# A change to a kernel

A Trainium2 kernel in raw Bass. Each change is traced through the code before it is run; then its result is given, and at the end why.

## The inputs

From the reference program:

~~~python
kernel_name = 'mk_decoder_preln_d4_seqx_r8_e8f1c8'
~~~

The reference program's inputs, by name, type and shape:

~~~text
x: float32 [4, 512, 128]
ctx_1024: float32 [4, 32, 128]
L0_attn_W_kv: float32 [128, 32]
L0_attn_g_kv: float32 [32]
L0_attn_W_kdec: float32 [32, 128]
L0_attn_W_vdec: float32 [32, 128]
L0_attn_W_q: float32 [128, 64]
L0_attn_W_qdec: float32 [64, 128]
L0_attn_W_krope: float32 [128, 512]
L0_attn_W_qrope: float32 [64, 512]
L0_attn_W_o: float32 [128, 128]
L0_xattn_Wq: float32 [128, 128]
L0_xattn_bq: float32 [128]
L0_xattn_Wk: float32 [128, 128]
L0_xattn_bk: float32 [128]
L0_xattn_Wv: float32 [128, 128]
L0_xattn_bv: float32 [128]
L0_xattn_Wo: float32 [128, 128]
L0_xattn_bo: float32 [128]
L0_ffn_rms_weight: float32 [128]
L0_ffn_gate_w: float32 [8, 128]
L0_ffn_w1: float32 [8, 448, 128]
L0_ffn_w2: float32 [8, 128, 448]
L0_ffn_w3: float32 [8, 448, 128]
L1_attn_Wq: float32 [128, 128]
L1_attn_Wk: float32 [128, 128]
L1_attn_Wv: float32 [128, 128]
L1_attn_Wo: float32 [128, 128]
L1_xattn_Wq: float32 [128, 128]
L1_xattn_bq: float32 [128]
L1_xattn_Wk: float32 [128, 128]
L1_xattn_bk: float32 [128]
L1_xattn_Wv: float32 [128, 128]
L1_xattn_bv: float32 [128]
L1_xattn_Wo: float32 [128, 128]
L1_xattn_bo: float32 [128]
L1_ffn_gate_w: float32 [128, 64]
L1_ffn_shared_gate_w: float32 [128, 1]
L1_ffn_shared_gate_up_w: float32 [128, 512]
L1_ffn_shared_down_w: float32 [256, 128]
L1_ffn_expert_gate_up_w: float32 [64, 128, 128]
L1_ffn_expert_down_w: float32 [64, 64, 128]
L2_attn_w_q: float32 [128, 128]
L2_attn_w_k: float32 [128, 128]
L2_attn_w_v: float32 [128, 128]
L2_attn_w_o: float32 [128, 128]
L2_attn_rel_emb: float32 [65, 8]
L2_ffn_gate_w: float32 [128, 8]
L2_ffn_gate_b: float32 [8]
L2_ffn_w1: float32 [8, 128, 512]
L2_ffn_b1: float32 [8, 512]
L2_ffn_w2: float32 [8, 512, 128]
L2_ffn_b2: float32 [8, 128]
L2_ffn_ws1: float32 [128, 512]
L2_ffn_bs1: float32 [512]
L2_ffn_ws2: float32 [512, 128]
L2_ffn_bs2: float32 [128]
L3_attn_wq: float32 [128, 64]
L3_attn_wk: float32 [128, 64]
L3_attn_wv: float32 [128, 64]
L3_attn_fcq_w: float32 [64, 1024]
L3_attn_fcq_b: float32 [1024]
L3_attn_fck_w: float32 [64, 1024]
L3_attn_fck_b: float32 [1024]
L3_attn_fcv_w: float32 [64, 1024]
L3_attn_fcv_b: float32 [1024]
L3_attn_fco_w: float32 [1024, 128]
L3_attn_fco_b: float32 [128]
L3_xattn_Wq: float32 [128, 128]
L3_xattn_bq: float32 [128]
L3_xattn_Wk: float32 [128, 128]
L3_xattn_bk: float32 [128]
L3_xattn_Wv: float32 [128, 128]
L3_xattn_bv: float32 [128]
L3_xattn_Wo: float32 [128, 128]
L3_xattn_bo: float32 [128]
L3_ffn_router_w: float32 [16, 128]
L3_ffn_bias: float32 [16]
L3_ffn_gate_w: float32 [16, 128, 128]
L3_ffn_up_w: float32 [16, 128, 128]
L3_ffn_down_w: float32 [16, 128, 128]
L3_ffn_sh_gate_w: float32 [128, 256]
L3_ffn_sh_up_w: float32 [128, 256]
L3_ffn_sh_down_w: float32 [256, 128]
~~~

## The kernel

This version passes the check below. Parts that the changes do not touch are left out, as marked.

~~~python
import numpy as np
import concourse.bass as bass
from concourse import mybir
from contextlib import ExitStack
F32 = mybir.dt.float32
BF16 = mybir.dt.bfloat16
F32R = mybir.dt.float32r
ALU = mybir.AluOpType
ACT = mybir.ActivationFunctionType
AX = mybir.AxisListType
B, S, D, H, M = 4, 512, 128, 16, 32
T = B * S
NC = 4
NEG = -1.0e30
class Pack:
    def __init__(self):
        self.at, self.n = {}, 0
# ... lines 18 to 90 left out
        for part in range(2):
# ... lines 92 to 155 left out
    E = a["L2_attn_rel_emb"]
# ... lines 157 to 165 left out
    b1 = np.concatenate([a["L2_ffn_b1"].reshape(32, 128), a["L2_ffn_bs1"].reshape(4, 128)], 0).T
# ... lines 167 to 199 left out
    up = np.concatenate([a["L2_ffn_w1"].transpose(1, 0, 2).reshape(128, 32, 128), a["L2_ffn_ws1"].reshape(128, 4, 128)], 1)
# ... lines 201 to 216 left out
    def __init__(self, sem, step=1):
        self.sem, self.step, self.n, self.at = sem, step, 0, {}
    def up(self, key):
        self.n += self.step
        assert self.at.get(key, self.n) == self.n, key
        self.at[key] = self.n
        return self.sem, self.step
# ... lines 224 to 235 left out
    def then_inc(self, sem, n):
        return self
class Eng:
    def __init__(self, e):
        self.e, self.seen = e, {}
    def wait_ge(self, sem, v):
        if self.e is not None and self.seen.get(sem.name, 0) < v:
            self.e.wait_ge(sem, v)
            self.seen[sem.name] = v
    def matmul(self, o, l, r, start=True, stop=True):
        return self.e.matmul(o, l, r, start=start, stop=stop) if self.e else Unwritten()
    def transpose(self, o, i, identity):
        n = i.shape[0]
        return self.e.transpose(o, i, identity[0:n, 0:n]) if self.e else Unwritten()
    def activation(self, o, i, f, bias=0.0, scale=1.0, accum=None):
        if not self.e:
            return Unwritten()
        if accum is None:
            return self.e.activation(o, i, f, bias=bias, scale=scale)
        return self.e.activation(o, i, f, bias=bias, scale=scale, accum_out=accum)
    def tt(self, o, a, b, op):
        return self.e.tensor_tensor(o, a, b, op) if self.e else Unwritten()
# ... lines 258 to 265 left out
    def copy(self, o, i):
        return self.e.tensor_copy(o, i) if self.e else Unwritten()
    def reduce(self, o, i, op, neg=False):
        return self.e.tensor_reduce(o, i, AX.X, op, negate=neg) if self.e else Unwritten()
# ... lines 270 to 283 left out
    def memset(self, o, v):
        return self.e.memset(o, v) if self.e else Unwritten()
    def max8(self, o, i):
        return self.e.max(o, i) if self.e else Unwritten()
    def match_replace(self, o, to_replace, values, imm):
        if not self.e:
            return Unwritten()
        return self.e.match_replace(out=o, in_to_replace=to_replace, in_values=values, imm_value=imm)
    def dma_start(self, o, i):
        return self.e.dma_start(o, i) if self.e else Unwritten()
# ... lines 294 to 296 left out
    def __init__(self, items):
        self.items, self.taken, self.of, self.before = items, [], {}, {}
    def take(self, key):
        n = len(self.taken)
        self.of[key] = self.items[n % len(self.items)]
        self.before[key] = self.taken[n - len(self.items)] if n >= len(self.items) else None
# ... lines 303 to 307 left out
    def __init__(self, items):
        super().__init__(items)
        self.last, self.out, self.turn, self.at = [None] * len(items), [False] * len(items), 0, {}
# ... lines 311 to 316 left out
        self.of[key], self.before[key], self.last[i], self.out[i] = self.items[i], self.last[i], key, True
# ... lines 318 to 322 left out
        for what, i in order:
# ... lines 324 to 327 left out
def view(ap, *dims):
    return bass.AP(ap.tensor, ap.offset, [list(ap.ap[0])] + [list(x) for x in dims])
def R(ap):
    return ap.bitcast(F32R)
def ch(c):
    return slice(c * 512, (c + 1) * 512)
def tile(c):
    return slice(c * 128, (c + 1) * 128)
class Stage:
    def __init__(self, tag):
        self.tag = tag
    def pe(self, e):
        pass
    def act(self, e):
        pass
    def dve(self, e):
        pass
    def pool(self, e):
        pass
    def sp(self, e):
        pass
class Kit:
    def __init__(self, nc, ins, ctx):
        self.nc, self.ins, self.ctx = nc, ins, ctx
# ... lines 352 to 354 left out
        self.xT = self.sb("xT_sb", T)
        self.lnT = self.sb("lnT_sb", T)
# ... lines 357 to 360 left out
        self.fw = self.sb("fw_sb", self.FN)
# ... lines 362 to 368 left out
        self.banks = ctx.enter_context(nc.psum_tensor("ps", [128, 8 * 512], F32))
        self.ps = [self.banks[:, ch(i)] for i in range(8)]
        self.areas = 0
        self.summed = self.event("summed")
        self.exped = self.event("exped")
        self.made_a = self.event("made_a")
        self.maxed = self.event("maxed")
        self.made_v = self.event("made_v")
        self.made_g = self.event("made_g")
        self.ended = self.event("ended")
        self.weights = [self.event(f"w{i}", 16) for i in range(4)]
        self.ffn = [self.event(f"f{i}", 16) for i in range(4)]
    def event(self, name, step=1):
        s = self.signals[name] = Signal(self.ctx.enter_context(self.nc.semaphore("s_" + name)), step)
        return s
    def sb(self, name, cols, dt=F32, rows=128):
        return self.ctx.enter_context(self.nc.sbuf_tensor(name, [rows, cols], dt))
    def dram(self, name, shape, dt=F32):
        return self.nc.dram_tensor("scr_" + name, shape, dt).ap()
    def cst(self, name):
        at, r, c = self.C.at[name]
        return self.wc[0:r, at:at + c]
    def wt(self, l, name, a=0, b=None):
        at, r, c = self.L[l].at[name]
        return self.wr[l % 2][0:r, at + a:at + (c if b is None else b)]
# ... lines 394 to 396 left out
        self.parts, self.np, self.nr = None, 0, parts
# ... lines 398 to 410 left out
    def skip(self, n):
        self.seg[0][1] = n
    def get(self, cols, rows=128):
# ... lines 414 to 418 left out
    def ring(self, n, cols, rows=128):
        return Slots([self.get(cols, rows) for _ in range(n)])
    def parting(self, n, cols):
        return Slots([self.part(cols) for _ in range(n)])
class Norm(Stage):
    def __init__(self, k, tag):
        super().__init__(tag)
        self.k = k
        A = Area(k)
        self.xc, self.sq, self.r = A.get(T), A.get(T), A.get(16)
    def pe(self, e):
        k, t = self.k, self.tag
        for c in range(NC):
            e.matmul(k.ps[c][:, :], k.cst("mean"), k.xT[:, ch(c)]).then_inc(*k.summed.up((t, "mean", c)))
        self.roots_pe(e)
    def roots_pe(self, e):
        k, t, sq = self.k, self.tag, self.sq
# ... lines 436 to 442 left out
                ins = e.matmul(k.ps[c][:, tile(i)], sq[:, tile(4 * c + i)], k.cst("id"))
# ... lines 444 to 472 left out
    def __init__(self, k, tag, hT, sq, r):
        Stage.__init__(self, tag)
        self.k, self.hT, self.sq, self.r = k, hT, sq, r
    def pe(self, e):
        self.roots_pe(e)
    def act(self, e):
        k, t = self.k, self.tag
        for c in range(NC):
            e.activation(self.sq[:, ch(c)], k.lnT[:, ch(c)], ACT.Square).then_inc(*k.made_a.up((t, "square", c)))
        self.roots_act(e, "eps6")
# ... lines 483 to 493 left out
        A = Area(k)
        self.kT, self.c4, self.Kb, self.Vb = A.get(128), A.get(512), A.get(2048), A.get(2048)
        self.Q, self.P, self.PT = A.ring(2, 512), A.ring(6, 512), A.ring(3, 512)
        self.O, self.st = A.ring(2, 512), A.ring(6, 64)
        ps = k.ps
        self.Sb, self.Tb, self.Ob, self.Mb = Slots([ps[0], ps[1]]), Slots([ps[2], ps[3]]), Slots([ps[4], ps[5]]), Slots([ps[6], ps[7]])
# ... lines 500 to 502 left out
        self.order = [("query", 0)]
# ... lines 504 to 545 left out
        for what, i in self.order:
# ... lines 547 to 559 left out
                    ins = e.transpose(self.Tb[i][:, tile(c)], self.P[i][:, tile(c)], k.cst("id"))
# ... lines 561 to 580 left out
        for what, i in self.order:
# ... lines 582 to 607 left out
        for what, i in self.order:
# ... lines 609 to 633 left out
        for what, i in self.order:
# ... lines 635 to 643 left out
        A = Area(k)
# ... lines 645 to 649 left out
        self.Mb = [k.ps[6], k.ps[7]]
# ... lines 651 to 654 left out
        Mb = self.Mb
# ... lines 656 to 664 left out
                ins = e.matmul(X[:, tile(a)], k.cst("ones")[0:1, :], k.wt(1, "xbv"), start=False)
# ... lines 666 to 768 left out
    def __init__(self, k, tag):
        super().__init__(tag)
        self.k = k
        A = Area(k)
        self.a = [A.get(512, rows=32) for _ in range(2)]
# ... lines 774 to 780 left out
            e.matmul(k.ps[2 + b % 2][:, :], k.ctxF[:, tile(b)], self.a[b % 2]).then_inc(*k.summed.up((t, "output", b)))
# ... lines 782 to 787 left out
    def dve(self, e):
        k, t = self.k, self.tag
        for b in range(B):
            e.wait_ge(*k.summed[t, "output", b])
            e.tt(k.xT[:, ch(b)], k.xT[:, ch(b)], k.ps[2 + b % 2][:, :], ALU.add).then_inc(*k.made_v.up((t, "output", b)))
# ... lines 793 to 800 left out
    def sp(self, e):
        for raw, (name, _) in zip(self.raw, self.tabs):
            e.dma_start(raw, self.k.ins[name]).then_inc(*self.picks.up("all" if name == self.tabs[-1][0] else name))
# ... lines 804 to 809 left out
    def __init__(self, k, tag, l, nJ, nR, by_query, causal, lag):
        super().__init__(tag)
        self.k, self.l, self.nJ, self.nR, self.by_query, self.causal, self.lag = k, l, nJ, nR, by_query, causal, lag
        self.order = []
        self.obias, self.rel = None, None
    def buffers(self, A):
        ps = self.k.ps
        self.Sb, self.Tb, self.Ob, self.Mb = Slots(ps[0:3]), Slots(ps[3:5]), Slots(ps[5:6]), Banks(ps[6:8])
# ... lines 818 to 820 left out
    shared = {"wide": "scaled", "output": "added"}
# ... lines 822 to 828 left out
        order, nJ, nR = self.order, self.nJ, self.nR
        LAG, PVLAG = self.lag
        batches = [(b, r, cb) for b in range(B) for r in range(nR) for cb in range(4)]
        bg, pend, pvq, n = [], [], [], [0]
        def step():
            for x in list(bg):
                if next(x, bg) is bg:
                    bg.remove(x)
# ... lines 837 to 909 left out
        k, t, W = self.k, self.tag, 128 // self.nJ
        self.begin_pe(e)
        for what, i in self.order:
# ... lines 913 to 924 left out
                    ins = e.transpose(self.Tb[i][:, tile(kt)], self.P[i][:, tile(kt)], k.cst("id"))
# ... lines 926 to 948 left out
                    ins = e.matmul(X[:, tile(c)], self.wide[:, tile(c)], k.cst("id"))
# ... lines 950 to 965 left out
        for what, i in self.order:
# ... lines 967 to 995 left out
        ins = e.activation(o, i, ACT.Copy) if made is k.made_a else e.copy(o, i)
# ... lines 997 to 1000 left out
        turns, W = 0, 128 // self.nJ
        before = None
        for what, i in self.order:
# ... lines 1004 to 1041 left out
        for what, i in self.order:
# ... lines 1043 to 1050 left out
        self.shared = self.shared | {"turn": "turn read", "sine": "sine read", "value": "value", "stack": "stack read", "near": "near",
                                     "weights": "weights", "near values": "near values", "near output": "near output"}
        A = Area(k, (k.fw, 0, k.FN), (k.wr[1], 2560, k.WR[1]), parts=11264)
# ... lines 1054 to 1130 left out
        if what in ("turn", "sine", "value", "stack", "near", "weights", "near values", "near output"):
            self.free(e, name)
            X = self.Mb[name]
        if what in ("turn", "sine"):
# ... lines 1135 to 1139 left out
                ins = e.matmul(X[:, tile(c)], k.cst("ones")[0:1, :], k.wt(2, "e0r"), start=False)
# ... lines 1141 to 1146 left out
        elif what in ("near", "weights", "near values", "near output"):
# ... lines 1148 to 1167 left out
        X = self.Mb["stack", i][:, :]
        ins = e.activation(o, X, ACT.Copy) if made is k.made_a else e.copy(o, X)
# ... lines 1170 to 1205 left out
        elif what in ("near", "weights", "near output"):
# ... lines 1207 to 1234 left out
        for what, i in self.order:
# ... lines 1236 to 1252 left out
        self.R, self.PS = A.get(512), A.ring(2, 512)
# ... lines 1254 to 1260 left out
        for what in ("weights", "near values", "near output"):
# ... lines 1262 to 1269 left out
        lo = 32 if qt == 0 else 0
# ... lines 1271 to 1317 left out
                ins = e.transpose(X[:, tile(c)], self.PS[i][:, tile(c)], k.cst("id"))
# ... lines 1319 to 1411 left out
class Turned(Stage):
# ... lines 1413 to 1595 left out
    def both_pe(self, e, u, v):
# ... lines 1597 to 1613 left out
        for n in range(max(len(terms) for _, terms, _, _, _ in work)):
            for X, terms, mask, key, old in work:
                if n < len(terms):
                    if n == 0 and old is not None:
                        e.wait_ge(*k.exped[old])
                    last = n == len(terms) - 1 and not self.causal
# ... lines 1620 to 1627 left out
    def fill_pe(self, e, u, X):
        k, (count, every) = self.k, self.fill
        if (u[2] * self.nP + u[3]) % every == 0:
            for _ in range(count):
                e.matmul(X[:, 0:512], k.idb[:, :], view(k.cmb[:, :], [0, 4], [1, 128]))
# ... lines 1633 to 1685 left out
    def dve(self, e):
# ... lines 1687 to 1689 left out
        for what, i in self.order:
            if what == "both":
# ... lines 1692 to 1695 left out
                M = self.M[b, g]
# ... lines 1697 to 1703 left out
            elif what == "low maxima":
                M, n = self.M[i], 8 * self.nP
                hi, lo = view(M[:, at:], [self.pitch, n]), view(M[:, at + 1:], [self.pitch, n])
# ... lines 1707 to 1751 left out
class Eights(Turned):
    shared = Turned.shared | {"maxima": "maxima"}
# ... lines 1754 to 1791 left out
    def stack_pe(self, e, i, parts):
# ... lines 1793 to 1796 left out
        for n, a in enumerate("qk"):
            hi, lo = parts[a]
# ... lines 1799 to 1822 left out
class Attention1(Eights):
    shared = Eights.shared | {"value": "value"}
# ... lines 1825 to 1899 left out
    def prepare_pool(self, e, what, i):
        k, t = self.k, self.tag
        if what == "rope":
            b, a = i
            o, hi, lo = self.f[i], self.HL[b, a, "hi"], self.HL[b, a, "lo"]
# ... lines 1905 to 1911 left out
class Attention0(Eights):
    shared = Eights.shared | {"kv": "kv", "norm": "norm", "query": "query", "content": "content", "value": "value"}
# ... lines 1914 to 2077 left out
    def prepare_pool(self, e, what, i):
        k, t = self.k, self.tag
        if what == "content":
            b, a = i
            hi, lo = self.CL[b, a, "hi"], self.CL[b, a, "lo"]
# ... lines 2083 to 2087 left out
        elif what == "rope":
            b, g, a = i
            o, hi, lo = self.f[i], self.HL[b, g, a, "hi"], self.HL[b, g, a, "lo"]
# ... lines 2091 to 2099 left out
class Attention3(Turned):
    shared = {"turned": "scaled", "output": "added", "narrow": "narrow", "bias": "bias", "maxima": "maxima", "queries": "queries",
# ... lines 2102 to 2279 left out
    def prepare_dve(self, e, what, i):
# ... lines 2281 to 2287 left out
        elif what in ("queries", "keys"):
            X, hi, lo = self.Mb[what, i], self.parts[what[0] + "h"], self.parts[what[0] + "l"]
# ... lines 2290 to 2312 left out
class Sparse(Stage):
    N = 32
    def __init__(self, k):
# ... lines 2316 to 2322 left out
        A, A1 = Area(k, parts=5 * T + 3 * 256), Area(k)
# ... lines 2324 to 2343 left out
    def bank(self, a):
        return self.k.ps[4 + a][:, 0:128]
    def weights(self, p, i):
        return self.k.fw[:, p * 384 + i * 128:p * 384 + i * 128 + 128]
# ... lines 2348 to 2406 left out
    def up_pe(self, e, p):
# ... lines 2408 to 2413 left out
    def down_pe(self, e, p):
        k, t = self.k, self.tag
        e.wait_ge(*k.made_v[t, "hidden", p])
        e.wait_ge(*k.made_v[t, "output parts", p - 1])
        e.matmul(self.bank(3), self.F[p % 3], self.weights(p, 2)).then_inc(*k.summed.up((t, "down", p)))
# ... lines 2419 to 2511 left out
    def begin_pool(self, e):
# ... lines 2513 to 2519 left out
        for i in range(8):
# ... lines 2521 to 2523 left out
            if i > 3:
                e.wait_ge(*k.summed[t, "shared down", i // 2 - 2])
            e.tt(f, self.SS[i % 2], self.SU[i % 2], ALU.mult).then_inc(*k.made_g.up((t, "half product", i)))
            e.wait_ge(*k.made_g[t, "half product", i])
            e.wait_ge(*k.made_g[t, "shared gate", NC - 1])
            e.tt(f, f, self.gate[:, ch(i // 2)], ALU.mult).then_inc(*k.made_g.up((t, "product", i)))
    def pool(self, e):
        k, t = self.k, self.tag
        self.begin_pool(e)
        for n in self.steps():
            if self.due(n - 2):
# ... lines 2535 to 2538 left out
                e.tt(self.ww[p % 4], g[:, 128 + 2 * p:130 + 2 * p], k.cst("either"), ALU.mult).then_inc(*k.made_g.up((t, "half weight", p)))
                e.wait_ge(*k.made_g[t, "half weight", p])
                e.tt(w, self.ww[p % 4][:, 0:1], self.ww[p % 4][:, 1:2], ALU.add).then_inc(*k.made_g.up((t, "weight", p)))
            if self.due(n):
                for name in ("none", "table", "weights"):
                    e.wait_ge(*self.stored[name])
# ... lines 2545 to 2547 left out
                e.gather(self.G[n % 4], self.tab, self.at[n % 4]).then_inc(*self.fetched[n % 4].up(n))
    def sp(self, e):
# ... lines 2550 to 2552 left out
        e.dma_start(self.code, bass.AP(code.tensor, 0, [[0, 128], [1, T]])).then_inc(*self.coded.up("in"))
        e.wait_ge(*k.made_g[t, "no token"])
        e.dma_start(self.tab[0:1, :], self.none).then_inc(*self.stored.up("none"))
        e.wait_ge(*k.made_a[t, "tokens", NC - 1])
        e.dma_start(rows(0, 128), view(r.rows, [192, 16], [1, 128])).then_inc(*self.stored.up("table"))
        e.wait_ge(*k.made_v[r.tag, "weights"])
        e.dma_start(rows(128, 64), view(r.rows[:, 128:], [192, 16], [1, 64])).then_inc(*self.stored.up("weights"))
        e.wait_ge(*k.made_a[t, "rows", NC - 1])
        e.dma_start(self.pos[:, :], self.places).then_inc(*self.stored.up("places"))
        e.wait_ge(*self.stored["places"])
        for p in range(self.N):
            if p > 1:
                e.wait_ge(*k.made_v[t, "matched", p - 2, 1])
            for h in range(2):
                e.dma_start(self.B[p % 2][64 * h:64 * h + 64, :], bass.AP(self.pos.tensor, (2 * p + h) * T, [[0, 64], [1, T]])
# ... lines 2568 to 2573 stand in the diff
        self.k, self.l, self.x, self.E, self.wT = k, l, x, E, wT
        self.Mb = [k.ps[6], k.ps[7]]
        self.steps = 0
        self.lg, self.w, self.sel = A1.get(16 * E), A1.get(16 * E), A1.get(16 * E)
        self.st = A1.get(32 + 128)
        self.gate = None
        self.bias = None
    def v3(self, s):
        return view(s, [self.E, 16], [1, self.E])
    def b3(self, s):
        return view(s, [1, 16], [0, self.E])
    def step(self, e, ins, key=None):
        k = self.k
        self.steps += 1
# ... lines 2588 to 2626 stand in the diff
        e.activation(self.w, self.w, ACT.Exp).then_inc(*k.exped.up((t, "w")))
    def act(self, e):
        self.exp_act(e)
    def shift_dve(self, e):
        self.step(e, e.reduce(self.st[:, 0:16], self.v3(self.lg), ALU.max))
        self.step(e, e.tt(self.v3(self.w), self.v3(self.lg), self.b3(self.st[:, 0:16]), ALU.subtract), (self.tag, "shifted"))
    def rank_dve(self, e, o, v, E, kk, t1, t2):
# ... lines 2634 to 2641 left out
    def norm_dve(self, e, key=None):
        st = self.st
        self.step(e, e.tt(self.w, self.w, self.sel, ALU.mult))
        self.step(e, e.reduce(st[:, 16:32], self.v3(self.w), ALU.add))
        self.step(e, e.reciprocal(st[:, 16:32], st[:, 16:32]))
        self.step(e, e.tt(self.v3(self.w), self.v3(self.w), self.b3(st[:, 16:32]), ALU.mult), key)
    def store_sp(self, e, scr, sem, rows):
        k, t = self.k, self.tag
# ... lines 2650 to 2671 stand in the diff
    def __init__(self, k, A1, rows):
        super().__init__(k, "route1", 1, A1, k.lnT, 64, None)
        self.er, self.rows = A1.get(1024), rows
        self.mbf = A1.get(512).bitcast(BF16)
    def logits_pe(self, e):
        k, t, E = self.k, self.tag, self.E
        for n in range(2):
            for i in range(8):
                ins = e.matmul(self.Mb[n][:, i * E:i * E + E], k.lnT[:, tile(8 * n + i)], k.wt(1, "gate"))
            ins.then_inc(*k.summed.up((t, "logits", n)))
# ... lines 2682 to 2691 left out
    def rows_pe(self, e, c, bank):
        k, t, E = self.k, self.tag, self.E
        e.wait_ge(*k.made_v[t, "taken", 1])
# ... lines 2695 to 2697 left out
    def choose_dve(self, e):
        k, t, st, E = self.k, self.tag, self.st, 64
# ... lines 2700 to 2717 left out
    def dve(self, e):
        k, t, E = self.k, self.tag, self.E
        self.steps = 0
        for n in range(2):
            e.wait_ge(*k.summed[t, "logits", n])
            self.step(e, e.copy(self.lg[:, ch(n)], self.Mb[n][:, :]), (t, "logits", n))
        self.choose_dve(e)
class Each:
    def __init__(self, k, tag, names):
        self.of = {n: k.event(f"{tag}_{n}", 16) for n in names}
    def up(self, name):
        return self.of[name].up(name)
# ... lines 2730 to 2739 stand in the diff
        e.activation(self.lg, self.lg, ACT.Sigmoid).then_inc(*k.exped.up((t, "w")))
    def choose_dve(self, e):
        k, t = self.k, self.tag
        s, gs, gq, pm = self.s, self.gs, self.gq, self.pm
        e.wait_ge(*k.exped[t, "w"])
        self.step(e, e.tt(self.v3(s), self.v3(self.lg), view(k.wt(3, "bias"), [0, 16], [1, 16]), ALU.add))
        col = lambda i: view(s[:, i:i + 1], [4, 64])
        first = True
        for i in range(4):
            for j in range(i + 1, 4):
                self.step(e, e.tt(gs if first else pm, col(i), col(j), ALU.add))
                if not first:
                    self.step(e, e.tt(gs, gs, pm, ALU.max))
                first = False
        self.rank_dve(e, gq, gs, 4, 2, self.t1, self.t2)
        v4 = lambda a: view(a, [4, 64], [1, 4])
# ... lines 2756 to 2763 stand in the diff
        self.step(e, e.reciprocal(st[:, 16:32], st[:, 0:16]))
# ... lines 2765 to 2963 stand in the diff
        self.k = k
    def dve(self, e):
        k = self.k
        for o, i in ((k.cmb, k.cm[:, :]), (k.idb, k.cst("id")), (k.trib, k.cst("tri")), (k.oneb, k.cst("ones"))):
            e.copy(o[:, :], i)
def build(nc, ins, out, dbg=None):
    ctx = ExitStack()
    k = Kit(nc, ins, ctx)
    stored = k.event("stored", 16)
# ... lines 2973 to 2981 left out
    def load_w(e, l):
        e.dma_start(k.wr[l % 2][:, 0:k.L[l].n], ins[f"w{l}"]).then_inc(*k.weights[l].up("in"))
    def load_f(e, l):
        e.dma_start(k.fw[:, 0:ins[f"f{l}"].shape[1]], ins[f"f{l}"]).then_inc(*k.ffn[l].up("in"))
# ... lines 2986 to 2988 left out
    def through(e, run):
        e.wait_ge(*start["all"])
        done = 0
        for i, part in enumerate(parts):
            e.wait_ge(*k.weights[i // 3]["in"])
# ... lines 2994 to 2998 left out
            if dbg is not None:
                all_ended(e, done)
                e.wait_ge(*stored["dbg", i])
    def pe(e):
        through(e, lambda s, e: s.pe(e))
    def act(e):
        through(e, lambda s, e: s.act(e))
    def dve(e):
        through(e, lambda s, e: s.dve(e))
    def pool(e):
        through(e, lambda s, e: s.pool(e))
    def sp(e):
# ... lines 3011 to 3067 left out
~~~

## The check

Each version is built for the chip and then run in the instruction-level simulator with its race detector on. The run must end, and the outputs must be finite and agree with the reference within bounds. A version can fail by a data race, a semaphore race, a deadlock, NaN or inf, wrong values, a read of memory that it has not written, or a refusal by the build. The simulator fills memory that was never written with NaN and refuses most reads of bytes that still belong to an earlier tile.

## Change 1, to the kernel above

~~~diff
--- before.py
+++ after.py
@@ -2568,6 +2568,7 @@
                             ).then_inc(*self.spread[p % 2].up(p if h else (p, 0)))
         e.wait_ge(*k.made_v[t, "matched", self.N - 1, 1])
         e.dma_start(self.inverse, bass.AP(code.tensor, T, [[0, 128], [1, T]])).then_inc(*self.coded.up("inverse"))
+BIG = 3e38
 class Routing(Stage):
     def __init__(self, k, tag, l, A1, x, E, wT):
         super().__init__(tag)
@@ -2588,39 +2589,17 @@
         key = key or (self.tag, "chain", self.steps)
         ins.then_inc(*k.made_v.up(key))
         e.wait_ge(*k.made_v[key])
-    def pe(self, e):
-        k, t, E = self.k, self.tag, self.E
-        gate = k.wt(self.l, "gate")
-        per = 512 // E
-        for n, i0 in enumerate(range(0, 16, per)):
-            for i in range(i0, min(i0 + per, 16)):
-                r = self.Mb[n % 2][:, (i - i0) * E:(i - i0) * E + E]
-                ins = e.matmul(r, self.x[:, tile(i)], gate, stop=self.bias is None)
-                if self.bias is not None:
-                    ins = e.matmul(r, k.cst("ones")[0:1, :], self.bias, start=False)
-            ins.then_inc(*k.summed.up((t, "logits", n)))
-        self.middle_pe(e)
-        e.wait_ge(*k.made_v[t, "weights"])
-        for c in range(NC):
-            e.wait_ge(*k.made_v[t, "rows", c - 2])
-            for i in range(4):
-                ins = e.transpose(self.Mb[c % 2][0:E, tile(i)], self.w[:, (4 * c + i) * E:(4 * c + i) * E + E], k.cst("id"))
-            ins.then_inc(*k.summed.up((t, "rows", c)))
-    def middle_pe(self, e):
-        pass
-    def dve(self, e):
+    def logits_dve(self, e):
         k, t, E = self.k, self.tag, self.E
         self.steps = 0
-        per = 512 // E
-        for n, i0 in enumerate(range(0, 16, per)):
-            m = min(per, 16 - i0)
-            e.wait_ge(*k.summed[t, "logits", n])
-            self.step(e, e.copy(self.lg[:, i0 * E:(i0 + m) * E], self.Mb[n % 2][:, 0:m * E]),
-                      (t, "logits" if i0 + m == 16 else "some logits"))
+        e.wait_ge(*k.summed[t, "logits", 0])
+        self.step(e, e.copy(self.lg, self.Mb[1][:, 0:16 * E]), (t, "logits"))
         self.choose_dve(e)
+    def rows_dve(self, e):
+        k, t, E = self.k, self.tag, self.E
         for c in range(NC):
             e.wait_ge(*k.summed[t, "rows", c])
-            e.copy(self.wT[0:E, ch(c)], self.Mb[c % 2][0:E, :]).then_inc(*k.made_v.up((t, "rows", c)))
+            e.copy(self.wT[0:E, ch(c)], self.Mb[1][0:E, :]).then_inc(*k.made_v.up((t, "rows", c)))
     def exp_act(self, e):
         k, t = self.k, self.tag
         e.wait_ge(*k.made_v[t, "shifted"])
@@ -2650,22 +2629,24 @@
         e.wait_ge(*k.made_v[t, "rows", NC - 1])
         e.dma_start(scr[0:rows, :], self.wT[0:rows, :]).then_inc(*sem.up("rows"))
 class Routing0(Routing):
-    def __init__(self, k, A1, x, wT):
-        super().__init__(k, "route0", 0, A1, x, 8, wT)
-        self.t1, self.t2 = A1.get(1024), A1.get(1024)
+    def __init__(self, k, A, x):
+        super().__init__(k, "route0", 0, A, x, 8, A.get(T, 8))
+        self.W = A.ring(2, T)
+        self.t1, self.t2 = self.W.items[0][:, 0:1024], self.W.items[0][:, 1024:2048]
     def choose_dve(self, e):
         self.shift_dve(e)
         e.wait_ge(*self.k.exped[self.tag, "w"])
         self.rank_dve(e, self.sel, self.w, 8, 2, self.t1, self.t2)
         self.norm_dve(e, (self.tag, "weights"))
 class Routing2(Routing):
-    def __init__(self, k, A1, x, wT):
-        super().__init__(k, "route2", 2, A1, x, 8, wT)
-        self.t1, self.t2 = A1.get(1024), A1.get(1024)
+    def __init__(self, k, A, x):
+        super().__init__(k, "route2", 2, A, x, 8, A.get(T, 8))
+        self.W = A.ring(2, T)
+        self.t1, self.t2 = A.get(1024), A.get(1024)
         self.bias = k.wt(2, "gateb")
     def choose_dve(self, e):
+        self.shift_dve(e)
         self.rank_dve(e, self.sel, self.lg, 8, 2, self.t1, self.t2)
-        self.shift_dve(e)
         e.wait_ge(*self.k.exped[self.tag, "w"])
         self.norm_dve(e, (self.tag, "weights"))
 class Routing1(Routing):
@@ -2730,10 +2711,11 @@
     def __getitem__(self, name):
         return self.of[name][name]
 class Routing3(Routing):
-    def __init__(self, k, A1, x, wT):
-        super().__init__(k, "route3", 3, A1, x, 16, wT)
-        self.s, self.gs, self.gq, self.pm = A1.get(256), A1.get(64), A1.get(64), A1.get(64)
-        self.t1, self.t2 = A1.get(4096), A1.get(4096)
+    def __init__(self, k, A, x):
+        super().__init__(k, "route3", 3, A, x, 16, A.get(T, 16))
+        self.W = A.ring(2, T)
+        self.s, self.gs, self.gq, self.pm = A.get(256), A.get(64), A.get(64), A.get(64)
+        self.t1, self.t2 = A.get(256), A.get(256)
     def act(self, e):
         k, t = self.k, self.tag
         e.wait_ge(*k.made_v[t, "logits"])
@@ -2756,8 +2738,13 @@
         self.step(e, e.tt(v4(s), v4(s), view(gq, [1, 64], [0, 4]), ALU.mult))
         self.step(e, e.ts(pm, gq, -1.0, ALU.add))
         self.step(e, e.tt(v4(s), v4(s), view(pm, [1, 64], [0, 4]), ALU.add))
-        self.rank_dve(e, self.sel, s, 16, 4, self.t1, self.t2)
         st = self.st
+        for i in range(16):
+            self.step(e, e.max8(st[:, 32 + 8 * i:40 + 8 * i], s[:, 16 * i:16 * i + 16]))
+        self.step(e, e.memset(view(st[:, 36:], [8, 16], [1, 4]), BIG))
+        for i in range(16):
+            self.step(e, e.match_replace(self.t1[:, 16 * i:16 * i + 16], st[:, 32 + 8 * i:40 + 8 * i], s[:, 16 * i:16 * i + 16], BIG))
+        self.step(e, e.tt(self.sel, self.t1, s, ALU.not_equal))
         self.step(e, e.tt(self.w, self.lg, self.sel, ALU.mult))
         self.step(e, e.reduce(st[:, 0:16], self.v3(self.w), ALU.add))
         self.step(e, e.ts(st[:, 0:16], st[:, 0:16], 1e-20, ALU.add))
@@ -2765,199 +2752,266 @@
         self.step(e, e.tt(self.v3(self.w), self.v3(self.w), self.b3(st[:, 16:32]), ALU.mult))
         self.step(e, e.ts(self.w, self.w, 2.5, ALU.mult), (t, "weights"))
 class Experts(Stage):
-    def __init__(self, k, l, A, x, units, scr, stored, fn, gated, bias=None):
+    def __init__(self, k, l, A, route, x, hidden, units, shared, ahead, rows_at, fn, gated, bias=None):
         super().__init__(f"experts{l}")
-        self.k, self.l, self.x, self.units, self.scr, self.stored = k, l, x, units, scr, stored
-        self.fn, self.gated, self.bias = fn, gated, bias
+        self.k, self.l, self.x, self.route, self.units, self.fn, self.gated, self.bias = k, l, x, route, units, fn, gated, bias
+        self.wT = route.wT
         self.w = 3 if gated else 2
-        self.W = A.ring(2, T)
+        self.W = route.W
         self.spread = [k.event(f"spread{l}_{i}", 16) for i in range(2)]
-        self.S, self.F = A.ring(4, 512), A.ring(3, 512)
-        self.H, self.A = A.parting(3, 768), A.parting(4, 1024)
-        self.G = Slots([k.ps[i] for i in ([4, 5] if gated else [4, 5, 6, 7])])
-        self.U = Slots([k.ps[6], k.ps[7]])
+        self.stored = k.event(f"stored{l}", 16)
+        self.scr = k.dram(f"w{l}", [16, T])
+        self.S, self.F = A.ring(4 if gated else 6, 512), A.ring(hidden, 512) if gated else None
+        self.H = A.parting(3, 256 * (self.w - 1))
+        self.G = Slots([k.ps[i] for i in ([4, 5] if gated else [4, 5, 6])])
+        self.U0, self.U = Slots([k.ps[6]]), Slots([k.ps[6], k.ps[7]])
         self.xh, self.xl = A.part(T), A.part(T)
-        self.order = [("part", 0, 0)]
-        n, late, pend = len(units), [], []
-        for u in range(n):
+        fill = [(u, c) for u in list(shared) + list(range(ahead)) for c in range(NC)]
+        main = [(u, c) for u in range(ahead, len(units)) if u not in shared for c in range(NC)]
+        self.shared, self.ahead, self.filled, self.main = list(shared), ahead, fill, main
+        self.last = fill[-1]
+        self.group, groups = {}, []
+        for u in range(len(units)):
+            if units[u] is not None:
+                if not groups or groups[-1] != units[u]:
+                    groups.append(units[u])
+                    self.W.take(len(groups) - 1)
+                self.group[u] = len(groups) - 1
+        self.groups = groups
+        self.last_of = {g: max(u for u in self.group if self.group[u] == g) for g in range(len(groups))}
+        n = sorted({u for u, c in main})
+        self.order = [("part", u, 0) for u in n[:2]] + [("logits", 0, 0)]
+        for u in n:
             self.H.take(u)
-            if units[u][0] is not None:
-                self.W.take(u)
-            for c in range(NC):
-                if c == 1 and u + 1 < n:
-                    self.order.append(("part", u + 1, 0))
-                self.order.append(("up", u, c))
-                for ring in (self.G, self.S, self.U, self.F, self.A):
-                    ring.take((u, c))
-                late.append((u, c))
-                if len(late) > 1:
-                    self.order.append(("parts", *late[0]))
-                    pend.append(late.pop(0))
+        pend = []
+        for i, uc in enumerate(fill):
+            if i == rows_at:
+                self.order.append(("rows", 0, 0))
+            self.order.append(("fill", *uc))
+            if uc[0] in self.shared:
+                pend.append(uc)
                 if len(pend) > 2:
                     self.order.append(("down", *pend.pop(0)))
-        self.order += [("parts", *x) for x in late] + [("down", *x) for x in pend + late]
-    def three(self, e, o, u, i, hi, lo, start, stop):
-        h = self.H[u]
-        wh, wl = R(h[:, i * 128:i * 128 + 128]), R(h[:, 384 + i * 128:384 + i * 128 + 128])
-        e.matmul(o, wh, R(hi), start=start, stop=False)
-        e.matmul(o, wh, R(lo), start=False, stop=False)
-        return e.matmul(o, wl, R(hi), start=False, stop=stop)
+        self.order += [("down", *uc) for uc in pend]
+        if rows_at >= len(fill):
+            self.order.append(("rows", 0, 0))
+        first, pend = [uc for uc in fill if uc[0] not in self.shared], []
+        self.first = list(first)
+        for i, (u, c) in enumerate(main):
+            if c == 1 and n.index(u) + 2 < len(n):
+                self.order.append(("part", n[n.index(u) + 2], 0))
+            if first:
+                self.order.append(("weigh", *first[0]))
+                pend.append(first.pop(0))
+            self.order.append(("up", u, c))
+            pend.append((u, c))
+            m = 2
+            while len(pend) > 2 and m:
+                self.order.append(("down", *pend.pop(0)))
+                m -= 1
+        self.order += [("down", *uc) for uc in pend]
+        self.downs = [(u, c) for what, u, c in self.order if what == "down"]
+        for what, u, c in self.order:
+            if what in ("fill", "up"):
+                self.G.take((u, c))
+                self.S.take((u, c))
+                if gated:
+                    (self.U0 if what == "fill" else self.U).take((u, c))
+                    self.F.take((u, c))
+    def weights(self, u, i):
+        return self.k.fw[:, (u * self.w + i) * 128:(u * self.w + i) * 128 + 128]
+    def three(self, e, o, u, i, c):
+        h, n = self.H[u], 128 * (self.w - 1)
+        wh, wl = R(h[:, i * 128:i * 128 + 128]), R(h[:, n + i * 128:n + i * 128 + 128])
+        hi, lo = R(self.xh[:, ch(c)]), R(self.xl[:, ch(c)])
+        e.matmul(o, wh, hi, start=True, stop=False)
+        e.matmul(o, wh, lo, start=False, stop=False)
+        return e.matmul(o, wl, hi, start=False, stop=True)
+    def logits_pe(self, e):
+        k, r = self.k, self.route
+        bank, E = r.Mb[1], r.E
+        if r.bias is not None:
+            e.matmul(bank[:, 0:16 * E], k.cst("ones")[0:1, :], view(r.bias, [0, 16], [1, E]), stop=False)
+        for i in range(16):
+            ins = e.matmul(bank[:, i * E:i * E + E], self.x[:, tile(i)], k.wt(self.l, "gate"), start=r.bias is None)
+        ins.then_inc(*k.summed.up((r.tag, "logits", 0)))
+    def rows_pe(self, e):
+        k, r = self.k, self.route
+        E = r.E
+        e.wait_ge(*k.made_v[r.tag, "weights"])
+        for c in range(NC):
+            e.wait_ge(*k.made_v[r.tag, "rows", c - 1])
+            for i in range(4):
+                ins = e.transpose(r.Mb[1][0:E, tile(i)], r.w[:, (4 * c + i) * E:(4 * c + i) * E + E], k.cst("id"))
+            ins.then_inc(*k.summed.up((r.tag, "rows", c)))
+    def fill_pe(self, e, u, c):
+        k, t = self.k, self.tag
+        uc = (u, c)
+        e.wait_ge(*k.ffn[self.l]["in"])
+        e.wait_ge(*k.made_a[t, "hidden", self.G.before[uc]])
+        e.matmul(self.G[uc][:, :], self.weights(u, 0), self.x[:, ch(c)]).then_inc(*k.summed.up((t, "gate", u, c)))
+        if self.gated:
+            e.wait_ge(*k.made_a[t, "copied", self.U0.before[uc]])
+            e.matmul(self.U0[uc][:, :], self.weights(u, 1), self.x[:, ch(c)]).then_inc(*k.summed.up((t, "up", u, c)))
+    def up_pe(self, e, u, c):
+        k, t = self.k, self.tag
+        uc = (u, c)
+        e.wait_ge(*k.made_v[t, "part", u])
+        e.wait_ge(*k.made_a[t, "hidden", self.G.before[uc]])
+        self.three(e, self.G[uc][:, :], u, 0, c).then_inc(*k.summed.up((t, "gate", u, c)))
+        if self.gated:
+            if self.U.before[uc] is not None:
+                e.wait_ge(*k.made_v[t, "product", self.U.before[uc]])
+            else:
+                e.wait_ge(*k.made_a[t, "copied", self.last])
+                e.wait_ge(*k.made_v[self.route.tag, "rows", NC - 1])
+            self.three(e, self.U[uc][:, :], u, 1, c).then_inc(*k.summed.up((t, "up", u, c)))
+    def down_pe(self, e, u, c):
+        k, t = self.k, self.tag
+        uc = (u, c)
+        if not self.gated:
+            e.wait_ge(*(k.made_a[t, "hidden", uc] if u in self.shared else k.made_g[t, "weighed", uc]))
+        elif u in self.shared:
+            e.wait_ge(*k.made_g[t, "product", uc])
+        elif uc in self.filled:
+            e.wait_ge(*k.made_g[t, "weighed", uc])
+        else:
+            e.wait_ge(*k.made_v[t, "product", uc])
+        first, last = u == self.downs[0][0], u == self.downs[-1][0]
+        e.matmul(k.ps[c][:, :], self.weights(u, self.w - 1), (self.F if self.gated else self.S)[uc], start=first, stop=last
+                 ).then_inc(*k.summed.up((t, "down", u, c)))
     def pe(self, e):
-        k, t, n = self.k, self.tag, len(self.units)
+        k = self.k
         for what, u, c in self.order:
-            uc = (u, c)
-            if what == "up":
-                e.wait_ge(*k.made_v[t, "part", u])
-                e.wait_ge(*k.made_a[t, "hidden", self.G.before[uc]])
-                self.three(e, self.G[uc][:, :], u, 0, self.xh[:, ch(c)], self.xl[:, ch(c)], True, True
-                           ).then_inc(*k.summed.up((t, "gate", u, c)))
+            if what == "logits":
+                self.logits_pe(e)
+            elif what == "rows":
+                self.rows_pe(e)
+            elif what == "fill":
+                self.fill_pe(e, u, c)
+            elif what == "up":
+                if self.l == 2 and (u, c) == self.main[0]:
+                    for i in range(NC):
+                        e.wait_ge(*k.made_v["route2", "rows", i])
+                        e.matmul(k.ps[i][:, :], k.wt(2, "b2"), self.wT[0:8, ch(i)], start=False, stop=False)
+                self.up_pe(e, u, c)
+            elif what == "down":
+                self.down_pe(e, u, c)
+    def hidden_act(self, e, u, c):
+        k, t = self.k, self.tag
+        uc, p = (u, c), self.S.before[u, c]
+        e.wait_ge(*k.summed[t, "gate", u, c])
+        if not self.gated and p is not None:
+            e.wait_ge(*k.summed[(t, "down") + p])
+        elif p in self.filled:
+            e.wait_ge(*k.made_g[t, "product", p])
+        elif p is not None:
+            e.wait_ge(*k.made_v[t, "product", p])
+        b = 0.0 if self.bias is None else k.wt(self.l, self.bias, u, u + 1)
+        e.activation(self.S[uc], self.G[uc][:, :], self.fn, bias=b).then_inc(*k.made_a.up((t, "hidden", uc)))
+    def copied_act(self, e, u, c):
+        k, t = self.k, self.tag
+        uc = (u, c)
+        e.wait_ge(*k.summed[t, "up", u, c])
+        if self.F.before[uc] is not None:
+            e.wait_ge(*k.summed[(t, "down") + self.F.before[uc]])
+        e.activation(self.F[uc], self.U0[uc][:, :], ACT.Copy).then_inc(*k.made_a.up((t, "copied", uc)))
+    def act(self, e):
+        k, t = self.k, self.tag
+        for c in range(NC):
+            e.activation(R(self.xh[:, ch(c)]), self.x[:, ch(c)], ACT.Copy).then_inc(*k.made_a.up((t, "upper", c)))
+        m = 128 * (self.w - 1)
+        for what, u, c in self.order:
+            if what == "part":
+                e.wait_ge(*k.ffn[self.l]["in"])
+                if self.H.before[u] is not None:
+                    e.wait_ge(*k.summed[t, "up" if self.gated else "gate", self.H.before[u], NC - 1])
+                e.activation(R(self.H[u][:, 0:m]), k.fw[:, u * self.w * 128:u * self.w * 128 + m], ACT.Copy
+                             ).then_inc(*k.made_a.up((t, "part", u)))
+            elif what == "logits":
+                self.route.act(e)
+            elif what == "fill":
+                self.hidden_act(e, u, c)
                 if self.gated:
-                    e.wait_ge(*k.made_v[t, "product", self.U.before[uc]])
-                    self.three(e, self.U[uc][:, :], u, 1, self.xh[:, ch(c)], self.xl[:, ch(c)], True, True
-                               ).then_inc(*k.summed.up((t, "up", u, c)))
-            elif what == "down":
-                a = self.A[uc]
-                e.wait_ge(*k.made_v[t, "parts", uc])
-                self.three(e, k.ps[c][:, :], u, self.w - 1, a[:, 0:512], a[:, 512:1024], u == 0, u == n - 1 and self.l != 2
-                           ).then_inc(*k.summed.up((t, "down", u, c)))
-        if self.l == 2:
-            for c in range(NC):
-                e.wait_ge(*k.made_v["route2", "rows", c])
-                e.matmul(k.ps[c][:, :], k.wt(2, "b2"), self.wT[0:8, ch(c)], start=False).then_inc(*k.summed.up((t, "end", c)))
-    def act(self, e):
-        k, t = self.k, self.tag
+                    self.copied_act(e, u, c)
+            elif what == "up":
+                self.hidden_act(e, u, c)
+    def dve(self, e):
+        k, t = self.k, self.tag
+        m = 128 * (self.w - 1)
+        for c in range(NC):
+            e.wait_ge(*k.made_a[t, "upper", c])
+            e.tt(R(self.xl[:, ch(c)]), self.x[:, ch(c)], self.xh[:, ch(c)], ALU.subtract).then_inc(*k.made_v.up((t, "lower", c)))
         for what, u, c in self.order:
             uc = (u, c)
             if what == "part":
-                e.wait_ge(*k.ffn[self.l]["in"])
-                if self.H.before[u] is not None:
-                    e.wait_ge(*k.summed[t, "down", self.H.before[u], NC - 1])
-                m = self.w * 128
-                e.activation(R(self.H[u][:, 0:m]), k.fw[:, u * m:u * m + m], ACT.Copy).then_inc(*k.made_a.up((t, "part", u)))
-            elif what == "up":
-                e.wait_ge(*k.summed[t, "gate", u, c])
-                if self.gated:
-                    e.wait_ge(*k.made_v[t, "product", self.S.before[uc]])
-                else:
-                    e.wait_ge(*k.made_v[t, "parts", self.S.before[uc]])
-                b = 0.0 if self.bias is None else k.wt(self.l, self.bias, u, u + 1)
-                e.activation(self.S[uc], self.G[uc][:, :], self.fn, bias=b).then_inc(*k.made_a.up((t, "hidden", uc)))
-            elif what == "parts":
-                f = (self.F if self.gated else self.S)[uc]
-                if self.gated:
-                    e.wait_ge(*k.made_v[t, "product", uc])
-                elif self.units[u][0] is not None:
-                    e.wait_ge(*k.made_g[t, "weighed", uc])
-                else:
-                    e.wait_ge(*k.made_a[t, "hidden", uc])
-                if self.A.before[uc] is not None:
-                    e.wait_ge(*k.summed[(t, "down") + self.A.before[uc]])
-                e.activation(R(self.A[uc][:, 0:512]), f, ACT.Copy).then_inc(*k.made_a.up((t, "parts", uc)))
-    def dve(self, e):
-        k, t = self.k, self.tag
-        for what, u, c in self.order:
-            uc = (u, c)
-            if what == "part":
-                m = self.w * 128
                 e.wait_ge(*k.made_a[t, "part", u])
-                e.tt(R(self.H[u][:, 384:384 + m]), k.fw[:, u * m:u * m + m], self.H[u][:, 0:m], ALU.subtract
+                e.tt(R(self.H[u][:, m:2 * m]), k.fw[:, u * self.w * 128:u * self.w * 128 + m], self.H[u][:, 0:m], ALU.subtract
                      ).then_inc(*k.made_v.up((t, "part", u)))
+            elif what == "logits":
+                self.route.logits_dve(e)
+            elif what == "rows":
+                self.route.rows_dve(e)
             elif what == "up" and self.gated:
-                if self.units[u][0] is not None:
-                    e.wait_ge(*k.made_g[t, "weighed", uc])
-                else:
-                    e.wait_ge(*k.made_a[t, "hidden", uc])
+                e.wait_ge(*k.made_g[t, "weighed", uc])
                 e.wait_ge(*k.summed[t, "up", u, c])
-                e.wait_ge(*k.made_v[t, "parts", self.F.before[uc]])
+                if self.F.before[uc] is not None:
+                    e.wait_ge(*k.summed[(t, "down") + self.F.before[uc]])
                 e.tt(self.F[uc], self.S[uc], self.U[uc][:, :], ALU.mult).then_inc(*k.made_v.up((t, "product", uc)))
-            elif what == "parts":
-                f = (self.F if self.gated else self.S)[uc]
-                e.wait_ge(*k.made_a[t, "parts", uc])
-                e.tt(R(self.A[uc][:, 512:1024]), f, self.A[uc][:, 0:512], ALU.subtract).then_inc(*k.made_v.up((t, "parts", uc)))
-        n = len(self.units)
         for c in range(NC):
             x = k.xT[:, ch(c)]
+            e.wait_ge(*k.summed[t, "down", self.downs[-1][0], c])
             if self.l == 2:
-                e.wait_ge(*k.summed[t, "end", c])
                 e.stt(x, k.ps[c][:, :], k.wt(2, "bs2"), x, ALU.add, ALU.add).then_inc(*k.made_v.up((t, "output", c)))
-                continue
-            e.wait_ge(*k.summed[t, "down", n - 1, c])
-            e.tt(x, x, k.ps[c][:, :], ALU.add).then_inc(*k.made_v.up((t, "output", c)))
-            if self.l == 0:
-                e.wait_ge(*k.made_v[t, "output", c])
-                e.tt(x, x, k.lnT[:, ch(c)], ALU.add).then_inc(*k.made_v.up((t, "sum", c)))
+            else:
+                if self.l == 0:
+                    e.wait_ge(*k.made_g[t, "sum", c])
+                e.tt(x, x, k.ps[c][:, :], ALU.add).then_inc(*k.made_v.up((t, "output", c)))
     def pool(self, e):
         k, t = self.k, self.tag
+        for uc in self.filled if self.gated else ():
+            e.wait_ge(*k.made_a[t, "copied", uc])
+            e.tt(self.F[uc], self.F[uc], self.S[uc], ALU.mult).then_inc(*k.made_g.up((t, "product", uc)))
+        if self.l == 0:
+            for c in range(NC):
+                x = k.xT[:, ch(c)]
+                e.tt(x, x, k.lnT[:, ch(c)], ALU.add).then_inc(*k.made_g.up((t, "sum", c)))
         for what, u, c in self.order:
-            if what == "up" and self.units[u][0] is not None:
-                e.wait_ge(*k.made_a[t, "hidden", (u, c)])
-                e.wait_ge(*self.spread[self.W.taken.index(u) % 2][u])
-                s = self.S[u, c]
-                e.tt(s, s, self.W[u][:, ch(c)], ALU.mult).then_inc(*k.made_g.up((t, "weighed", (u, c))))
+            if what in ("weigh", "up"):
+                g = self.group[u]
+                s = (self.F if what == "weigh" else self.S)[u, c]
+                e.wait_ge(*(k.made_g[t, "product", (u, c)] if what == "weigh" else k.made_a[t, "hidden", (u, c)]))
+                e.wait_ge(*self.spread[g % 2][g])
+                e.tt(s, s, self.W[g][:, ch(c)], ALU.mult).then_inc(*k.made_g.up((t, "weighed", (u, c))))
     def sp(self, e):
         k, t = self.k, self.tag
+        self.route.store_sp(e, self.scr, self.stored, self.route.E)
         e.wait_ge(*self.stored["rows"])
-        for n, u in enumerate(self.W.taken):
-            rows = self.units[u][0]
-            if self.W.before[u] is not None:
-                e.wait_ge(*k.made_g[t, "weighed", (self.W.before[u], NC - 1)])
+        for g, rows in enumerate(self.groups):
+            if self.W.before[g] is not None:
+                e.wait_ge(*k.made_g[t, "weighed", (self.last_of[self.W.before[g]], NC - 1)])
             c = 128 // len(rows)
             for i, r in enumerate(rows):
-                e.dma_start(self.W[u][i * c:i * c + c, :], bass.AP(self.scr.tensor, r * T, [[0, c], [1, T]])
-                            ).then_inc(*self.spread[n % 2].up(u if i == len(rows) - 1 else (u, i)))
-class Parts(Stage):
-    def __init__(self, k, X):
-        super().__init__("parts" + X.tag)
-        self.k, self.X = k, X
-    def act(self, e):
-        X = self.X
-        for c in range(NC):
-            e.activation(R(X.xh[:, ch(c)]), X.x[:, ch(c)], ACT.Copy).then_inc(*self.k.made_a.up((self.tag, c)))
-    def dve(self, e):
-        X = self.X
-        for c in range(NC):
-            e.wait_ge(*self.k.made_a[self.tag, c])
-            e.tt(R(X.xl[:, ch(c)]), X.x[:, ch(c)], X.xh[:, ch(c)], ALU.subtract)
-class Store(Stage):
-    def __init__(self, k, routing, scr, stored):
-        super().__init__(routing.tag + "s")
-        self.k, self.routing, self.scr, self.stored = k, routing, scr, stored
-    def act(self, e):
-        e.wait_ge(*self.stored["rows"])
-    def sp(self, e):
-        k, r = self.k, self.routing
-        r.store_sp(e, self.scr, self.stored, r.E)
+                e.dma_start(self.W[g][i * c:i * c + c, :], bass.AP(self.scr.tensor, r * T, [[0, c], [1, T]])
+                            ).then_inc(*self.spread[g % 2].up(g if i == len(rows) - 1 else (g, i)))
 def ffn_stages(k, l):
-    EPARTS = 2 * T + 3 * 768 + 4 * 1024
     before = [Norm(k, f"norm_ffn{l}")]
     if l == 1:
         return before + [Sparse(k)]
-    A, A1 = Area(k, parts=EPARTS), Area(k, parts=0 if l == 3 else EPARTS)
-    stored = k.event(f"stored{l}", 16)
-    scr = k.dram(f"w{l}", [16, T])
+    A = Area(k, parts=2 * T + 3 * (256 if l == 2 else 512))
     if l == 0:
-        hT, sq, wT = A1.get(T), A1.get(T), A1.get(T, 8)
-        before.append(RootMean(k, "root_mean", hT, sq, A1.get(16)))
-        r = Routing0(k, A1, hT, wT)
+        hT = A.get(T)
+        r = Routing0(k, A, hT)
+        before.append(RootMean(k, "root_mean", hT, r.W.items[1], A.get(16)))
         units = []
         for p in range(4):
-            units += [([2 * p], 0)] * 3 + [([2 * p, 2 * p + 1], 0)] + [([2 * p + 1], 0)] * 3
-        X = Experts(k, 0, A, hT, units, scr, stored, ACT.Silu, True)
-    elif l == 2:
-        wT = A.get(T, 8)
-        A1.skip(T)
-        r = Routing2(k, A1, k.lnT, wT)
-        units = [([u // 4], 0) for u in range(32)] + [(None, 0)] * 4
-        X = Experts(k, 2, A, k.lnT, units, scr, stored, ACT.Gelu, False, "b1")
-        X.wT = wT
-    else:
-        wT = A1.get(T, 16)
-        r = Routing3(k, A1, k.lnT, wT)
-        units = [([e], 0) for e in range(16)] + [(None, 0)] * 2
-        X = Experts(k, 3, A, k.lnT, units, scr, stored, ACT.Silu, True)
-    if l == 3:
-        return before + [r, Store(k, r, scr, stored), Parts(k, X), X]
-    return before + [Parts(k, X), r, Store(k, r, scr, stored), X]
+            units += [[2 * p]] * 3 + [[2 * p, 2 * p + 1]] + [[2 * p + 1]] * 3
+        return before + [Experts(k, 0, A, r, hT, 10, units, [], 2, 8, ACT.Silu, True)]
+    if l == 2:
+        units = [[u // 4] for u in range(32)] + [None] * 4
+        return before + [Experts(k, 2, A, Routing2(k, A, k.lnT), k.lnT, 0, units, range(32, 36), 0, 10, ACT.Gelu, False, "b1")]
+    units = [[e] for e in range(16)] + [None] * 2
+    return before + [Experts(k, 3, A, Routing3(k, A, k.lnT), k.lnT, 7, units, range(16, 18), 1, 12, ACT.Silu, True)]
 class Shared(Stage):
     def __init__(self, k):
         super().__init__("shared")
~~~

### Trace

1. The hunks in order.
   - `BIG = 3e38` is added.
   - `Routing.pe`, `middle_pe` and `dve` go. `logits_dve` and `rows_dve` replace them and use only `Mb[1]`, which is bank 7.
   - `Routing0`, `Routing2` and `Routing3` take one Area and own `W`, a ring of two [128, T] slots. `Routing0` puts `t1,t2` inside `W.items[0]`.
   - `Routing3` replaces its rank with `max8`, `memset`, `match_replace` and `not_equal` on `st` and `t1`.
   - `Experts` is rewritten with "fill", "weigh", "up" and "down" entries, banks 0-3 for sums, 4-7 for G and U, and rings S, F, H and W. W is now taken per group, not per unit.
   - `Parts` and `Store` go, and `ffn_stages` has new numbers: ahead 2, 0, 1 and rows_at 8, 10, 12.

2. `Routing3` ranking. `st` has 160 columns; `max8` fills 32..159. `view(st[:, 36:], [8, 16], [1, 4])` covers 36..39, then 44..47, up to 156..159, so four of each eight become BIG. `match_replace` writes all 16×16 = 256 columns of `t1`, which holds 256. `ALU.not_equal` then marks exactly the replaced places. Every instruction goes through `self.step`, which waits on its own increment. This closes.

3. Logits. Without bias, 16 matmuls with start=True write disjoint columns of bank 7. By the Trainium skill's PSUM page a first matmul clears flags, not data, and none of these accumulates, so finished columns stay. With bias (l=2), one start matmul covers columns 0..127 and sets their flags, and the 16 others have start=False, so on the chip they add. The copy `self.Mb[1][:, 0:16 * E]` reads 128 or 256 written columns.

4. Rows. Can the transposes overwrite logits in bank 7 too soon? `e.wait_ge(*k.made_v[r.tag, "weights"])` comes after the logits copy on DVE. Each later c waits `"rows", c - 1`, so one bank is enough. The first main "up" tiles, which may use bank 7, wait `self.route.tag, "rows", NC - 1`. Closed.

5. Fill on l=0. `fill` is (0,0)..(0,3),(1,0)..(1,3), eight entries. F has 10 slots, so no fill reuses one. S has 4: the hidden of (1,0) waits `k.made_g[t, "product", p]` for p=(0,0). Pool makes products first, each after `"copied"`; ACT increments "hidden" before "copied" on the same counter, so S is covered as well. Bank 6 is guarded by `"copied", self.U0.before[uc]`. No cycle appears.

6. PSUM sums on l=0. The order is weigh(0,0), up(2,0), weigh(0,1), up(2,1), down(0,0), down(2,0), weigh(0,2), up(2,2), down(0,1), down(2,1), and so on. For each c the first down has u=0, matching `first = u == self.downs[0][0]`; the last has u=27. On l=2 the first is unit 32 for each c, and the `b2` matmul comes after all shared downs with start=False. The sums hold.

7. F reuse in main, l=0. up(2,0) and up(2,1) take slots 8 and 9; up(2,2) takes slot 0 after (0,0), and DVE waits `summed[(t, "down") + ...]` for (0,0). PE issues that down before up(2,2), so there is no deadlock. H: part 4 goes in at c==1 of unit 2 with nothing before it; part 5 at c==1 of unit 3 waits unit 2's up at c=3, which is earlier. Closed.

8. `x += lnT` moved to Pool: DVE waits `k.made_g[t, "sum", c]` before it touches `xT`. Both operands are SBUF, legal for Pool. Closed.

9. W on l=0. The units are [0],[0],[0],[0,1],[1],[1],[1],[2]..., so `group` gives units 0,1,2 → 0, unit 3 → 1, units 4,5,6 → 2. There are 12 groups. `W.take` by group gives group 0 slot 0, group 1 slot 1, group 2 slot 0 with `before[2] = 0`. `last_of[0] = max(0,1,2) = 2`.

10. When does Pool read W slot 0 for group 0? Pool walks "weigh" and "up" in order: weigh(0,0), up(2,0), weigh(0,1), up(2,1), weigh(0,2), up(2,2), weigh(0,3), up(2,3), then weigh(1,0), up(3,0), weigh(1,1), up(3,1), weigh(1,2), up(3,2), weigh(1,3), up(3,3). Unit 1 is group 0, so weigh(1,0..3) run `e.tt(s, s, self.W[g][:, ch(c)], ALU.mult)` on slot 0 after up(2,3). The highest-numbered unit of the group is not the last one weighed.

11. What does the refill wait for? In `sp`, g=2 does `e.wait_ge(*k.made_g[t, "weighed", (self.last_of[self.W.before[g]], NC - 1)])`, which is ("weighed", (2,3)): the eighth "weighed" increment of the stage. weigh(1,0) makes the ninth and weigh(1,3) the fifteenth. The `dma_start` into `self.W[2]`, the same [128, T] slot, is therefore released while four reads of slot 0 are still to come.

12. Does anything else order them? The DMA reads only `scr`. weigh(1,c) waits on its product and on `self.spread[0][0]`, the load of group 0, which was met long before. The SP program between g=1 and g=2 has no other wait. weigh(1,3) also sits behind up(3,2), which needs PE, ACT and Pool work, so the DMA can land first and unit 1 would then be weighed with expert 2's rows. There is no edge in either direction.

13. Other groups of l=0. Group 1 is unit 3 alone, read by up(3,0..3); group 3 (slot 1) waits (3,3), correct. Group 2 ends with unit 6 in order, correct. On l=3 ahead is 1, every weighed unit is its own group, and weigh(0,3) makes what group 2 waits for, (0,3): correct. On l=2 nothing is ahead. Only group 0 of l=0 is exposed.

14. Space. The Area lines are left out, so no total can be formed. Part sizes agree: l=0 and l=3 use 2T + 3×512, with H of 256×2 = 512; l=2 uses 256.

15. Weighing. The unordered refill of W slot 0 against weigh(1,0..3) is present on every schedule as a missing order, and a race detector should report it before any output comparison. Wrong values would be its consequence. The forecast is a data race.

Verdict before the run: it fails with a data race (chance of passing: 5 in 100).

### Result

The version failed with a data race.

~~~text
RaceCondition: Single-core race (core 0)
WRITE(work13) without proper synchronization with prior op READ(work13) which is Pool instruction #171, but this WRITE is only synchronized with Pool instructions through #170. The current op is SDMA packets on HWDGE queue of SP (qSPDynamicHW) engines 0,1,2,3,4,5,6,7,8,9,10,11,12,13,14,15 (#13 on engine 0).
Prior Instruction I-25728 :  PL TensorTensor wait:S[s_made_g]>=150 out=[dt.float32@work13_set+12848:[[16128, 128], [1, 512]]] in=[dt.float32@work13_set+12848:[[16128, 128], [1, 512]], dt.float32@work13_set+4640:[[16128, 128], [1, 512]]] op=AluOpType.mult  update:S[s_made_g]++1
Current Instruction I-27982 :  SP DMACopy wait:S[s_made_g]>=165 out=[dt.float32@work13_set+4640:[[16128, 128], [1, 2048]]] in=[dt.float32@scr_w0_set+2048:[[0, 128], [1, 2048]]] queue=qSPDynamicHW mode=Copy oob_is_err=True cce_op=AluOpType.bypass single_packet=False ant_dge_precooked=True  update:S[s_spread0_0]+=16
~~~

## Why change 1 failed

Another version passed the same check. Against the failing version:

~~~diff
--- before.py
+++ after.py
@@ -2778,7 +2778,6 @@
                     self.W.take(len(groups) - 1)
                 self.group[u] = len(groups) - 1
         self.groups = groups
-        self.last_of = {g: max(u for u in self.group if self.group[u] == g) for g in range(len(groups))}
         n = sorted({u for u, c in main})
         self.order = [("part", u, 0) for u in n[:2]] + [("logits", 0, 0)]
         for u in n:
@@ -2811,6 +2810,7 @@
                 m -= 1
         self.order += [("down", *uc) for uc in pend]
         self.downs = [(u, c) for what, u, c in self.order if what == "down"]
+        self.last_of = {self.group[u]: (u, c) for what, u, c in self.order if what == "weigh" or what == "up"}
         for what, u, c in self.order:
             if what in ("fill", "up"):
                 self.G.take((u, c))
@@ -2833,7 +2833,8 @@
         if r.bias is not None:
             e.matmul(bank[:, 0:16 * E], k.cst("ones")[0:1, :], view(r.bias, [0, 16], [1, E]), stop=False)
         for i in range(16):
-            ins = e.matmul(bank[:, i * E:i * E + E], self.x[:, tile(i)], k.wt(self.l, "gate"), start=r.bias is None)
+            ins = e.matmul(bank[:, i * E:i * E + E], self.x[:, tile(i)], k.wt(self.l, "gate"), start=r.bias is None,
+                           stop=r.bias is None or i == 15)
         ins.then_inc(*k.summed.up((r.tag, "logits", 0)))
     def rows_pe(self, e):
         k, r = self.k, self.route
@@ -2989,7 +2990,7 @@
         e.wait_ge(*self.stored["rows"])
         for g, rows in enumerate(self.groups):
             if self.W.before[g] is not None:
-                e.wait_ge(*k.made_g[t, "weighed", (self.last_of[self.W.before[g]], NC - 1)])
+                e.wait_ge(*k.made_g[t, "weighed", self.last_of[self.W.before[g]]])
             c = 128 // len(rows)
             for i, r in enumerate(rows):
                 e.dma_start(self.W[g][i * c:i * c + c, :], bass.AP(self.scr.tensor, r * T, [[0, c], [1, T]])
~~~

The refill of a `W` slot waits for the wrong last reader. `self.last_of` takes `max(u for u in self.group if self.group[u] == g)`, so for group 0 on layer 0 (units 0, 1, 2) it names unit 2. `self.order`, however, puts `("weigh", *first[0])` for the ahead units 0 and 1 between the "up" entries, so unit 1 is weighed beside unit 3, after (2,3).

The counts fit the message. Pool makes 8 products (146 to 153, by (1,0)'s wait of 150), 4 sums (154 to 157), then eight weighings, (2,3) being 165. SP waits `s_made_g` >= 165 and overwrites `work13_set+4640` with row 1 (`scr_w0_set+2048`), which is group 2. The next Pool instruction, #171, is weigh(1,0), reading columns from +4640; reads continue to weigh(1,3), count 172.

In the earlier kernel `W` was taken per unit, weighings followed unit order, and the refill waited for that unit's column 3.

The repair builds `last_of` from `self.order`, so group 0 gives (1,3), and waits on it directly. That is a cure. The diff's `stop` change alters only the logits matmuls that have a bias, on layer 2, so it has no part in this race.

The deciding rule, from the code and message, is that a refill must wait for the slot's last read. The skill calls engines unsynchronized apart from semaphores, so a chip could weigh with the wrong row; that is not run.

The trace in hindsight. Step 11 decided it, resting on step 10's walk: the wait stops at the eighth "weighed" increment while the ninth to fifteenth include four reads of slot 0. The message's 165 and #171 confirm this.

Step 12 is false where it says "unit 1 would then be weighed with expert 2's rows". Group 2 of layer 0 is `[2 * p + 1]` with p = 0, so the row is expert 1's; the message's source offset 2048 is row 1.

Step 14 formed no total because the Area lines are left out; the run got past the build, which settles space. The run stops at the race, so step 2 and the layer 2 and layer 3 parts of steps 3, 6 and 13 are not tested by this result.

To carry over. When a change lets a ring slot be shared by several units and weighs some of them out of unit order, take the slot's last reader from the emitted order, not from the highest unit number, and compare it with the refill's wait.
